# A change to a kernel

A Trainium2 kernel in raw Bass. Each change is traced through the code before it is run; then its result is given, and at the end why.

## The inputs

The reference program's inputs, by name, type and shape:

~~~text
x: float32 [16, 128, 144]
cond_1152: float32 [16, 144]
L0_cond_w_qkv: float32 [144, 432]
L0_cond_b_qkv: float32 [432]
L0_cond_w_proj: float32 [144, 144]
L0_cond_b_proj: float32 [144]
L0_cond_w_fc1: float32 [144, 576]
L0_cond_b_fc1: float32 [576]
L0_cond_w_fc2: float32 [576, 144]
L0_cond_b_fc2: float32 [144]
L0_cond_w_ada: float32 [144, 864]
L0_cond_b_ada: float32 [864]
~~~

## The kernel

This version passes the check below.

~~~python
from contextlib import ExitStack
import numpy as np
import concourse.bass as bass
from concourse import mybir
F32 = mybir.dt.float32
BF16 = mybir.dt.bfloat16
ACT = mybir.ActivationFunctionType
ALU = mybir.AluOpType
AX = mybir.AxisListType
B, N, D, H = 16, 128, 144, 16
HD = D // H
HID = 4 * D
P = 128
EPS = 1e-6
SCALE = float(HD) ** -0.5
LEFT = D - P
PARTS = 3
SPLIT_ROWS = 6 * LEFT
LROWS = SPLIT_ROWS + PARTS
GB = 2
GT = GB * N
GROUPS = B // GB
QKC = 3
QKR = 2 * D // QKC
PROD_ROWS = PARTS * PARTS * HD
MAX_ROW = 96
SROWS = MAX_ROW + PARTS
QUADS = H // 4
VW = HD + 1
SLOTS = 4
HCH = [(0, 128), (128, 128), (256, 128), (384, 96), (480, 96)]
NCH = len(HCH)
WCOLS = 3 * D + D + HID
C_V, C_P, C_F = 2 * D, 3 * D, 4 * D
BF16_ONES = float(np.array([0x3F803F80], np.uint32).view(np.float32)[0])
SPARE = 128
def build(nc, x, cond, w_all, w_fc2, w_ada, masks, out):
    ctx = ExitStack()
    with ctx:
        def sb(name, shape, dt=F32):
            return ctx.enter_context(nc.sbuf_tensor(name, shape, dt))
        def sem(name):
            return ctx.enter_context(nc.semaphore(name))
        bank = [ctx.enter_context(nc.psum_tensor(f"bank{i}", [P, 512], F32)) for i in range(8)]
        parts_d = nc.dram_tensor("parts_d", [B, PARTS + 2, HD, 2, H, N], BF16, kind="Internal").ap()
        left_d = nc.dram_tensor("left_d", [B, 4 * LEFT], F32, kind="Internal").ap()
        gate_d = nc.dram_tensor("gate_d", [B, 2 * D], F32, kind="Internal").ap()
        ident = sb("ident", [P, P])
        ident_b = sb("ident_b", [P, P], BF16)
        zeros = sb("zeros", [P, H])
        epsilon = sb("epsilon", [P, GB])
        mhalf = sb("mhalf", [P, B])
        msk = sb("msk", [LROWS, 2])
        wm = sb("wm", [P, WCOLS])
        wl = sb("wl", [LROWS, WCOLS], BF16)
        wlf = sb("wlf", [LROWS, WCOLS])
        wlr = sb("wlr", [LROWS, WCOLS])
        wlb = sb("wlb", [LROWS, WCOLS], BF16)
        w2 = sb("w2", [P, NCH, D])
        wa = sb("wa", [P, 6 * D])
        wal = sb("wal", [LEFT + 1, 6 * D])
        cs = sb("cs", [B, D])
        ce = sb("ce", [B, D])
        cr = sb("cr", [B, D])
        ct = sb("ct", [P, B])
        ctl = sb("ctl", [LEFT + 1, B])
        mod = sb("mod", [P, 4, B])
        left_r = sb("left_r", [B, 4 * LEFT])
        gate_r = sb("gate_r", [B, 2 * D])
        bl = sb("bl", [P, B, 4 * LEFT])
        gates = sb("gates", [P, B, 2 * D])
        xs = sb("xs", [P, B, D])
        x1 = sb("x1", [P, B, D])
        st = sb("st", [P, B, 6])
        mv = sb("mv", [P, B, 2])
        ve = sb("ve", [P, B])
        rs = sb("rs", [P, B])
        st2 = sb("st2", [P, 2, GB, 6])
        mv2 = sb("mv2", [P, 2, GB, 2])
        ve2 = sb("ve2", [P, 2, GB])
        rs2 = sb("rs2", [P, 2, GB])
        xn = sb("xn", [P, 2, GB, D])
        lm = sb("lm", [P, GB, LEFT])
        lv = sb("lv", [P, GB, LEFT])
        lr = sb("lr", [P, GB, LEFT])
        lt = sb("lt", [P, 2, GB, LROWS], BF16)
        ht = sb("ht", [P, 2, GT])
        hl = sb("hl", [LROWS, 2, GT], BF16)
        qkp = sb("qkp", [QKR, 2, PARTS, QKC, GT], BF16)
        qkr = sb("qkr", [QKR, 2, QKC, GT])
        v_all = sb("v_all", [P, B, H, VW])
        qt = sb("qt", [P, SLOTS, H * N], BF16)
        kt = sb("kt", [P, SLOTS, H * N], BF16)
        vt = sb("vt", [P, SLOTS, H, VW])
        nm = sb("nm", [P, 2, H])
        nmr = sb("nmr", [P, H])
        nmp = sb("nmp", [P, PARTS, H], BF16)
        nmt = sb("nmt", [PARTS * H, N], BF16)
        ex = sb("ex", [P, QUADS, 4 * N])
        ot = sb("ot", [P, QUADS * N])
        rd = sb("rd", [P, H])
        at = sb("at", [P, D])
        alr = sb("alr", [P, LEFT])
        alt = sb("alt", [P, LROWS], BF16)
        att = sb("att", [P, N])
        atl = sb("atl", [LROWS, N], BF16)
        pr = sb("pr", [P, D])
        hg = sb("hg", [P, 2, NCH, GT])
        fr = sb("fr", [P, 2, GB, D])
        yo = sb("yo", [P, 2, GB, D])
        passed = sem("passed")
        cond_in, wa_in, wm_in, wrest_in, wl_in, w2_in, x_in = (sem(n) for n in (
            "cond_in", "wa_in", "wm_in", "wrest_in", "wl_in", "w2_in", "x_in"))
        consts, ident_zero, cleared, set_by_dve = sem("consts"), sem("ident_zero"), sem("cleared"), sem("set_by_dve")
        silu_exp, silu_step, silu_ready = sem("silu_exp"), sem("silu_step"), sem("silu_ready")
        ct_turned, ct_copied, ada_done, mod_ready = sem("ct_turned"), sem("ct_copied"), sem("ada_done"), sem("mod_ready")
        rows_ready, rows_out, bl_in, gates_in = sem("rows_ready"), sem("rows_out"), sem("bl_in"), sem("gates_in")
        wl_step, wl_ready = sem("wl_step"), sem("wl_ready")
        stat_step, mv_ready, ve_ready, rs_ready = sem("stat_step"), sem("mv_ready"), sem("ve_ready"), sem("rs_ready")
        xn_ready = [sem("xn_ready0"), sem("xn_ready2")]
        left_step = [sem("left_step0"), sem("left_step2")]
        left_ready = [sem("left_ready0"), sem("left_ready2")]
        xt_done = [sem("xt_done0"), sem("xt_done2")]
        ht_ready = [sem("ht_ready0"), sem("ht_ready2")]
        hl_ready = [sem("hl_ready0"), sem("hl_ready2")]
        qk_done, hi_ready, rest_ready, mid_ready, lo_ready = (sem(n) for n in (
            "qk_done", "hi_ready", "rest_ready", "mid_ready", "lo_ready"))
        v_done, v_copied, ones_set = sem("v_done"), sem("v_copied"), sem("ones_set")
        parts_out = [sem(f"parts_out{p}") for p in range(2)]
        qk_in, v_in = ([sem(f"{n}{k}") for k in range(SLOTS)] for n in ("qk_in", "v_in"))
        max_in = sem("max_in")
        s_done, max_ready, nm_step, nm_ready = sem("s_done"), sem("max_ready"), sem("nm_step"), sem("nm_ready")
        nmt_done, nmt_copied = sem("nmt_done"), sem("nmt_copied")
        st_done, ex_ready, pv_done, ot_copied = sem("st_done"), sem("ex_ready"), sem("pv_done"), sem("ot_copied")
        on_done, rd_ready, at_ready = sem("on_done"), sem("rd_ready"), sem("at_ready")
        alt_step, alt_ready, att_done, att_copied = sem("alt_step"), sem("alt_ready"), sem("att_done"), sem("att_copied")
        proj_done, pr_ready, x1_ready = sem("proj_done"), sem("pr_ready"), sem("x1_ready")
        st2_done, mv2_ready, ve2_ready, rs2_ready = sem("st2_done"), sem("mv2_ready"), sem("ve2_ready"), sem("rs2_ready")
        f1_done, g_ready, f2_done, fr_ready, y_ready = (sem(n) for n in (
            "f1_done", "g_ready", "f2_done", "fr_ready", "y_ready"))
        y_out = [sem(f"y_out{p}") for p in range(2)]
        block = ctx.enter_context(nc.Block())
        x_tok = x.rearrange("b n d -> n b d")
        out_tok = out.rearrange("b n d -> n b d")
        def head(i, j):
            h = 4 * i + j
            return slice(h * N, (h + 1) * N)
        def units(engine, unit):
            unit(0, 0, 0)
            with engine.Fori(0, B // SLOTS - 1) as it:
                for k in range(SLOTS):
                    unit(SLOTS * it + 1 + k, 1 + k, it)
            for k in range(SLOTS - 1):
                unit(B - SLOTS + 1 + k, 1 + k, B // SLOTS - 1)
        def ahead(u, n):
            return not isinstance(u, int) or u + n < B
        @block.sync
        def _(sp):
            for s in (*parts_out, *y_out):
                sp.sem_inc(s, SPARE)
            sp.dma_start(cs[:, :], cond).then_inc(cond_in, 16)
            sp.dma_start(wa[:, :], w_ada[0:P, :]).then_inc(wa_in, 16)
            sp.dma_start(wal[:, :], w_ada[P:D + 1, :]).then_inc(wa_in, 16)
            for q in range(4):
                sp.dma_start(xs[:, 4 * q:4 * q + 4, :], x_tok[:, 4 * q:4 * q + 4, :]).then_inc(x_in, 16)
            sp.dma_start(msk[:, :], masks).then_inc(wl_in, 16)
            lrows, brow = w_all[P:D, :], w_all[D:D + 1, :]
            sp.dma_start(wlf[0:SPLIT_ROWS, :], bass.AP(tensor=lrows.tensor, offset=lrows.offset,
                         ap=[[0, 6], [WCOLS, LEFT], [1, WCOLS]])).then_inc(wl_in, 16)
            sp.dma_start(wlf[SPLIT_ROWS:LROWS, :], bass.AP(tensor=brow.tensor, offset=brow.offset,
                         ap=[[0, PARTS], [1, WCOLS]])).then_inc(wl_in, 16)
            sp.dma_start(wm[:, 0:C_P], w_all[0:P, 0:C_P]).then_inc(wm_in, 16)
            sp.wait_ge(rows_ready, 6)
            sp.dma_start(left_d, left_r[:, :]).then_inc(rows_out, 16)
            sp.dma_start(gate_d, gate_r[:, :]).then_inc(rows_out, 16)
            sp.wait_ge(rows_out, 32)
            sp.dma_start(bl[:, :, :], bass.AP(tensor=left_d.tensor, offset=left_d.offset,
                         ap=[[0, P], [1, B * 4 * LEFT]])).then_inc(bl_in, 16)
            sp.dma_start(wm[:, C_P:WCOLS], w_all[0:P, C_P:WCOLS]).then_inc(wrest_in, 16)
            sp.dma_start(gates[:, :, :], bass.AP(tensor=gate_d.tensor, offset=gate_d.offset,
                         ap=[[0, P], [1, B * 2 * D]])).then_inc(gates_in, 16)
            sp.dma_start(w2[:, 0:3, :], w_fc2[0:3 * P, :].rearrange("(c p) n -> p c n", p=P)).then_inc(w2_in, 16)
            sp.dma_start(w2[0:96, 3, :], w_fc2[HCH[3][0]:HCH[4][0], :]).then_inc(w2_in, 16)
            sp.dma_start(w2[0:97, 4, :], w_fc2[HCH[4][0]:HID + 1, :]).then_inc(w2_in, 16)
            def parts_store(g, p):
                sp.wait_ge(lo_ready, QKC * (g + 1) + SPARE)
                for b in range(GB):
                    dst = parts_d[bass.ds(g * GB + b, 1)].rearrange("o l (c e) a h t -> (e a h) (o l c) t", c=QKC)
                    src = qkp[:, p, :, :, b * N:(b + 1) * N].rearrange("p l c t -> p (l c) t")
                    sp.dma_start(dst[:, 0:PARTS * QKC], src).then_inc(parts_out[p], 16)
                    sp.dma_start(dst[:, PARTS * QKC:(PARTS + 2) * QKC], src[:, 0:2 * QKC]).then_inc(parts_out[p], 16)
            with sp.Fori(0, GROUPS // 2) as i:
                for p in range(2):
                    parts_store(2 * i + p, p)
            def qk_load(b, slot):
                k = parts_d[bass.ds(b, 1), 0:PARTS, :, 1].rearrange("o l d h t -> (o l d) (h t)")
                q = parts_d[bass.ds(b, 1), 0:PARTS, :, 0].rearrange("o l d h t -> (o l d) (h t)")
                row, block_of = 2 * H * N, HD * 2 * H * N
                for tile, a, rot in ((kt, k, 0), (qt, q, block_of)):
                    src = bass.AP(tensor=a.tensor, offset=a.offset, ap=[[row, PARTS * HD], [rot, PARTS], [1, H * N]])
                    sp.dma_start(tile[0:PROD_ROWS, slot, :], src).then_inc(qk_in[slot], 16)
            def v_load(b, slot):
                sp.dma_start(vt[:, slot], v_all[:, bass.ds(b, 1)].rearrange("p o h w -> p (o h) w")).then_inc(v_in[slot], 16)
            def max_load(b, slot):
                sp.wait_ge(nmt_copied, b + 1)
                sp.dma_start(qt[MAX_ROW:SROWS, slot, :], nmt[:, :]).then_inc(max_in, 16)
            for p in range(2):
                sp.wait_ge(parts_out[p], SPARE + 64 * GROUPS // 2)
            sp.wait_ge(cleared, 2)
            for b in range(3):
                qk_load(b, b)
            sp.wait_ge(v_copied, SPARE + GROUPS)
            for b in range(2):
                v_load(b, b)
            max_load(0, 0)
            def attention_loads(u, k, it):
                if ahead(u, 1):
                    max_load(u + 1, (k + 1) % SLOTS)
                if ahead(u, 2):
                    sp.wait_ge(pv_done, 4 * (u - 1) + SPARE)
                    sp.sem_inc(passed, 1)
                    v_load(u + 2, (k + 2) % SLOTS)
                if ahead(u, 3):
                    sp.wait_ge(st_done, 4 * u + SPARE)
                    sp.sem_inc(passed, 1)
                    qk_load(u + 3, (k + 3) % SLOTS)
            units(sp, attention_loads)
            with sp.Fori(0, GROUPS // 2) as i:
                for p in range(2):
                    g = 2 * i + p
                    sp.wait_ge(y_ready, GB * (g + 1) + SPARE)
                    sp.dma_start(out_tok[:, bass.ds(g * GB, GB), :], yo[:, p]).then_inc(y_out[p], 16)
            for p in range(2):
                sp.wait_ge(y_out[p], SPARE + 16 * GROUPS // 2)
        @block.gpsimd
        def _(pool):
            for s in (x1_ready, y_ready):
                pool.sem_inc(s, SPARE)
            nc.gpsimd.memset(ident[:, :], 0.0).then_inc(ident_zero, 1)
            nc.gpsimd.memset(ident_b[:, :], 0.0).then_inc(ident_zero, 1)
            pool.wait_ge(ident_zero, 2)
            for m in (ident, ident_b):
                nc.gpsimd.affine_select(out=m[:, :], in_=m[:, :], compare_op=ALU.not_equal, fill=1.0, base=0,
                                        pattern=[[-1, P]], channel_multiplier=1).then_inc(consts, 1)
            nc.gpsimd.memset(mhalf[:, :], -0.5).then_inc(ones_set, 1)
            nc.gpsimd.memset(zeros[:, :], 0.0).then_inc(ones_set, 1)
            nc.gpsimd.memset(epsilon[:, :], EPS).then_inc(ones_set, 1)
            nc.gpsimd.memset(lt[:, :, :, SPLIT_ROWS:LROWS], 1.0).then_inc(ones_set, 1)
            nc.gpsimd.memset(alt[:, SPLIT_ROWS:LROWS], 1.0).then_inc(ones_set, 1)
            nc.gpsimd.memset(v_all[:, :, :, HD:VW], 1.0).then_inc(ones_set, 1)
            pool.wait_ge(ones_set, 6)
            nc.gpsimd.memset(kt[64:MAX_ROW, :, :].bitcast(F32), 0.0).then_inc(cleared, 1)
            nc.gpsimd.memset(qt[64:MAX_ROW, :, :].bitcast(F32), 0.0).then_inc(cleared, 1)
            pool.wait_ge(cleared, 2)
            pool.wait_ge(mv_ready, B)
            nc.gpsimd.tensor_scalar(ve[:, :], mv[:, :, 1], EPS, None, ALU.add).then_inc(ve_ready, 1)
            pool.wait_ge(ve_ready, 1)
            pool.wait_ge(ones_set, 6)
            nc.gpsimd.tensor_tensor(rs[:, :], ve[:, :], mhalf[:, :], ALU.pow).then_inc(rs_ready, 1)
            def left_parts(ph, g, p):
                step = left_step[ph]
                shift, scale = 2 * ph * LEFT, (2 * ph + 1) * LEFT
                sh = bl[:, bass.ds(g * GB, GB), shift:shift + LEFT]
                L = lt[:, p, :, 0:SPLIT_ROWS].rearrange("p b (r w) -> p b r w", w=LEFT)
                a1 = L[:, :, 0]
                def times(v, r):
                    return v[:, :, None, :].to_broadcast([P, GB, r, LEFT])
                pool.wait_ge(xn_ready[ph], g + 1)
                nc.gpsimd.tensor_tensor(lm[:, :, :], xn[:, p, :, P:D], bl[:, bass.ds(g * GB, GB), scale:scale + LEFT],
                                        ALU.mult).then_inc(step, 1)
                pool.wait_ge(step, 4 * g + 1)
                nc.gpsimd.tensor_tensor(lv[:, :, :], lm[:, :, :], sh, ALU.add).then_inc(step, 1)
                nc.gpsimd.tensor_tensor(L[:, :, 0:3], times(lm, 3), times(sh, 3), ALU.add).then_inc(step, 1)
                pool.wait_ge(step, 4 * g + 3)
                nc.gpsimd.tensor_tensor(lr[:, :, :], lv[:, :, :], a1, ALU.subtract).then_inc(step, 1)
                nc.gpsimd.tensor_tensor(L[:, :, 3:5], times(lv, 2), times(a1, 2), ALU.subtract).then_inc(left_ready[ph], 1)
                pool.wait_ge(step, 4 * g + 4)
                pool.wait_ge(left_ready[ph], 2 * g + 1)
                nc.gpsimd.tensor_tensor(L[:, :, 5], lr[:, :, :], L[:, :, 3], ALU.subtract).then_inc(left_ready[ph], 1)
            pool.wait_ge(bl_in, 16)
            left_parts(0, 0, 0)
            left_parts(0, 1, 1)
            def pool_phase0(g, p):
                pool.wait_ge(xt_done[0], g + 1)
                left_parts(0, g + 2, p)
            with pool.Fori(0, GROUPS // 2 - 1) as i:
                for p in range(2):
                    pool_phase0(2 * i + p, p)
            def alt_parts(v, n):
                pool.wait_ge(at_ready, n + 1 + SPARE)
                pool.wait_ge(att_done, n + SPARE)
                la = alt[:, 0:SPLIT_ROWS].rearrange("p (r w) -> p r w", w=LEFT)
                nc.gpsimd.tensor_tensor(la[:, 0:3], v[:, None, :].to_broadcast([P, 3, LEFT]),
                                        zeros[:, None, :].to_broadcast([P, 3, LEFT]), ALU.add).then_inc(alt_step, 1)
                pool.wait_ge(alt_step, 2 * n + 1)
                nc.gpsimd.tensor_tensor(alr[:, :], v, la[:, 0], ALU.subtract).then_inc(alt_step, 1)
                nc.gpsimd.tensor_tensor(la[:, 3:5], v[:, None, :].to_broadcast([P, 2, LEFT]),
                                        la[:, 0:1].to_broadcast([P, 2, LEFT]), ALU.subtract).then_inc(alt_ready, 1)
                pool.wait_ge(alt_step, 2 * n + 2)
                pool.wait_ge(alt_ready, 2 * n + 1)
                nc.gpsimd.tensor_tensor(la[:, 5], alr[:, :], la[:, 3], ALU.subtract).then_inc(alt_ready, 1)
            def residual(n):
                pool.wait_ge(pr_ready, n + 1 + SPARE)
                nc.gpsimd.tensor_tensor(x1[:, bass.ds(n, 1)].rearrange("p o d -> p (o d)"), pr[:, :],
                                        xs[:, bass.ds(n, 1)].rearrange("p o d -> p (o d)"), ALU.add).then_inc(x1_ready, 1)
            def pool_attention(u, k, it):
                if isinstance(u, int) and u == 0:
                    return
                alt_parts(at[:, P:D], u - 1)
                residual(u - 1)
            units(pool, pool_attention)
            alt_parts(at[:, P:D], B - 1)
            residual(B - 1)
            def rstd2(g, p):
                pool.wait_ge(mv2_ready, GB * (g + 1))
                nc.gpsimd.tensor_tensor(ve2[:, p], mv2[:, p, :, 1], epsilon[:, :], ALU.add).then_inc(ve2_ready, 1)
                pool.wait_ge(ve2_ready, g + 1)
                nc.gpsimd.tensor_tensor(rs2[:, p], ve2[:, p], mhalf[:, 0:GB], ALU.pow).then_inc(rs2_ready, 1)
            def residual2(it, p):
                g = 2 * it + p
                for b in range(GB):
                    pool.wait_ge(fr_ready, GB * g + b + 1 + SPARE)
                    pool.wait_ge(y_out[p], 16 * it + SPARE)
                    nc.gpsimd.tensor_tensor(yo[:, p, b], fr[:, p, b],
                                            x1[:, bass.ds(g * GB + b, 1)].rearrange("p o d -> p (o d)"),
                                            ALU.add).then_inc(y_ready, 1)
            for g in range(2):
                rstd2(g, g)
                left_parts(1, g, g)
            with pool.Fori(0, GROUPS // 2 - 1) as i:
                for p in range(2):
                    g = 2 * i + p
                    rstd2(g + 2, p)
                    pool.wait_ge(xt_done[1], g + 1)
                    left_parts(1, g + 2, p)
                    residual2(i, p)
            for p in range(2):
                residual2(GROUPS // 2 - 1, p)
        @block.scalar
        def _(act):
            for s in (v_copied, ex_ready, ot_copied, att_copied, g_ready):
                act.sem_inc(s, SPARE)
            act.wait_ge(cond_in, 16)
            nc.scalar.activation(ce[:, :], cs[:, :], ACT.Exp, scale=-1.0).then_inc(silu_exp, 1)
            act.wait_ge(ada_done, 1)
            for q in range(4):
                nc.scalar.activation(mod[:, q, :], bank[2][:, q * B:(q + 1) * B], ACT.Copy, bias=float(q % 2))\
                    .then_inc(mod_ready, 1)
            def modulate(ph, g, p):
                act.wait_ge(xt_done[ph], g + 1)
                for b in range(GB):
                    s = bass.ds(g * GB + b, 1)
                    ins = nc.scalar.activation(ht[:, p, b * N:(b + 1) * N], bank[0][:, b * N:(b + 1) * N], ACT.Identity,
                                               bias=mod[:, 2 * ph, s], scale=mod[:, 2 * ph + 1, s])
                    ins.then_inc(ht_ready[ph], 1)
            act.wait_ge(mod_ready, 4)
            modulate(0, 0, 0)
            def act_phase0(it, p, last):
                g = 2 * it + p
                if not last:
                    modulate(0, g + 1, 1 - p)
                act.wait_ge(parts_out[p], 64 * it + SPARE)
                for c in range(QKC):
                    act.wait_ge(qk_done, QKC * g + c + 1)
                    nc.scalar.activation(qkp[:, p, 0, c, :], bank[2 + c][0:QKR, 0:GT], ACT.Copy).then_inc(hi_ready, 1)
                act.wait_ge(v_done, g + 1)
                nc.scalar.activation(v_all[:, bass.ds(g * GB, GB), :, 0:HD].rearrange("p b h d -> p (b h) d"),
                                     bank[5][:, 0:GB * D].rearrange("p (k d) -> p k d", d=HD),
                                     ACT.Copy).then_inc(v_copied, 1)
                for c in range(QKC):
                    act.wait_ge(rest_ready, QKC * g + c + 1 + SPARE)
                    nc.scalar.activation(qkp[:, p, 1, c, :], qkr[:, p, c, :], ACT.Copy).then_inc(mid_ready, 1)
            with act.Fori(0, GROUPS // 2 - 1) as i:
                for p in range(2):
                    act_phase0(i, p, False)
            act_phase0(GROUPS // 2 - 1, 0, False)
            act_phase0(GROUPS // 2 - 1, 1, True)
            def nmt_copy(b):
                act.wait_ge(nmt_done, b + 1)
                nc.scalar.activation(nmt[:, :], bank[6][0:PARTS * H, 2 * N:2 * N + N // 2].bitcast(BF16), ACT.Copy)\
                    .then_inc(nmt_copied, 1)
            nmt_copy(0)
            def att_copy(n):
                act.wait_ge(att_done, n + 1 + SPARE)
                act.wait_ge(proj_done, n + SPARE)
                nc.scalar.activation(att[:, :], bank[6][:, 0:N], ACT.Copy).then_inc(att_copied, 1)
                nc.scalar.activation(atl[:, :], bank[6][0:LROWS, N:N + N // 2].bitcast(BF16), ACT.Copy)\
                    .then_inc(att_copied, 1)
            def act_attention(u, k, it):
                for i in range(QUADS):
                    act.wait_ge(st_done, QUADS * u + i + 1 + SPARE)
                    act.wait_ge(pv_done, QUADS * (u - 1) + i + 1 + SPARE)
                    nc.scalar.activation(ex[:, i, :], bank[2 + i % 2][:, :], ACT.Exp, scale=SCALE).then_inc(ex_ready, 1)
                    if i == 0 and ahead(u, 1):
                        act.wait_ge(max_in, 16 * (u + 1))
                        nmt_copy(u + 1)
                if not (isinstance(u, int) and u == 0):
                    att_copy(u - 1)
                act.wait_ge(pv_done, QUADS * (u + 1) + SPARE)
                act.wait_ge(on_done, u + SPARE)
                nc.scalar.activation(ot[:, :], bank[4][:, :], ACT.Copy).then_inc(ot_copied, 1)
            units(act, act_attention)
            att_copy(B - 1)
            modulate(1, 0, 0)
            def act_mlp(g, p, last):
                for c, (_, m) in enumerate(HCH):
                    act.wait_ge(f1_done, NCH * g + c + 1)
                    act.wait_ge(f2_done, GB * (g - 1) + SPARE)
                    nc.scalar.activation(hg[0:m, p, c, :], bank[2 + c % 4][0:m, 0:GT], ACT.Gelu_apprx_tanh)\
                        .then_inc(g_ready, 1)
                    if c == 2 and not last:
                        modulate(1, g + 1, 1 - p)
            with act.Fori(0, GROUPS // 2 - 1) as i:
                for p in range(2):
                    act_mlp(2 * i + p, p, False)
            act_mlp(GROUPS - 2, 0, False)
            act_mlp(GROUPS - 1, 1, True)
        @block.vector
        def _(dve):
            for s in (lo_ready, rest_ready, pr_ready, at_ready, fr_ready):
                dve.sem_inc(s, SPARE)
            nc.vector.memset(bank[4][:, :], 0.0).then_inc(set_by_dve, 1)
            nc.vector.memset(ctl[:, :], 1.0).then_inc(silu_step, 1)
            nc.vector.memset(hg[96:97, :, NCH - 1, :], 1.0).then_inc(set_by_dve, 1)
            nc.vector.memset(kt[MAX_ROW:SROWS, :, :].bitcast(F32), BF16_ONES).then_inc(set_by_dve, 1)
            dve.wait_ge(silu_exp, 1)
            nc.vector.tensor_scalar(cr[:, :], ce[:, :], 1.0, None, ALU.add).then_inc(silu_step, 1)
            dve.wait_ge(silu_step, 2)
            nc.vector.reciprocal(ce[:, :], cr[:, :]).then_inc(silu_step, 1)
            dve.wait_ge(silu_step, 3)
            nc.vector.tensor_tensor(cr[:, :], cs[:, :], ce[:, :], ALU.mult).then_inc(silu_ready, 1)
            dve.wait_ge(ct_turned, 1)
            nc.vector.tensor_copy(ct[:, :], bank[0][:, 0:B]).then_inc(ct_copied, 1)
            nc.vector.tensor_copy(ctl[0:LEFT, :], bank[0][0:LEFT, B:2 * B]).then_inc(ct_copied, 1)
            dve.wait_ge(ada_done, 2)
            for f in range(2):
                src = bank[6 + f]
                left = 2 * f * LEFT
                nc.vector.tensor_copy(left_r[:, left:left + LEFT], src[0:B, P:D]).then_inc(rows_ready, 1)
                nc.vector.tensor_scalar(left_r[:, left + LEFT:left + 2 * LEFT], src[0:B, D + P:2 * D], 1.0, None,
                                        ALU.add).then_inc(rows_ready, 1)
                nc.vector.tensor_copy(gate_r[:, f * D:(f + 1) * D], src[0:B, 2 * D:3 * D]).then_inc(rows_ready, 1)
            for b in range(B):
                if b % 4 == 0:
                    dve.wait_ge(x_in, 64)
                nc.vector.bn_stats(st[:, b, :], xs[:, b, :]).then_inc(stat_step, 1)
            for b in range(B):
                dve.wait_ge(stat_step, b + 1)
                nc.vector.bn_aggr(mv[:, b, :], st[:, b, :]).then_inc(mv_ready, 1)
            def weight_parts(n, lo, hi):
                c = slice(lo, hi)
                nc.vector.tensor_copy(wlb[:, c], wlf[:, c]).then_inc(wl_step, 1)
                dve.wait_ge(wl_step, 3 * n + 1)
                nc.vector.scalar_tensor_tensor(out=wlr[:, c], in0=wlb[:, c], scalar=msk[:, 0:1], in1=wlf[:, c],
                                               op0=ALU.mult, op1=ALU.add).then_inc(wl_step, 1)
                dve.wait_ge(wl_step, 3 * n + 2)
                nc.vector.tensor_copy(wlb[:, c], wlr[:, c]).then_inc(wl_step, 1)
                dve.wait_ge(wl_step, 3 * n + 3)
                nc.vector.scalar_tensor_tensor(out=wl[:, c], in0=wlb[:, c], scalar=msk[:, 1:2], in1=wlr[:, c],
                                               op0=ALU.mult, op1=ALU.add).then_inc(wl_ready, 1)
            def normalise(ph, g, p):
                for b in range(GB):
                    s = bass.ds(g * GB + b, 1)
                    src = (xs, x1)[ph][:, s].rearrange("p o d -> p (o d)")
                    mean = mv[:, s, 0] if ph == 0 else mv2[:, p, b, 0:1]
                    rstd = rs[:, s] if ph == 0 else rs2[:, p, b:b + 1]
                    ins = nc.vector.tensor_scalar(xn[:, p, b, :], src, mean, rstd, ALU.subtract, ALU.mult)
                ins.then_inc(xn_ready[ph], 1)
            def left_copy(ph, g, p):
                dve.wait_ge(xt_done[ph], g + 1)
                nc.vector.tensor_copy(hl[:, p, :], bank[1][0:LROWS, 0:GT // 2].bitcast(BF16)).then_inc(hl_ready[ph], 1)
            dve.wait_ge(rs_ready, 1)
            normalise(0, 0, 0)
            normalise(0, 1, 1)
            dve.wait_ge(wl_in, 48)
            weight_parts(0, 0, C_P)
            weight_parts(1, C_P, WCOLS)
            left_copy(0, 0, 0)
            def dve_phase0(g, p, more, last):
                if more:
                    dve.wait_ge(xt_done[0], g + 1)
                    normalise(0, g + 2, p)
                if not last:
                    left_copy(0, g + 1, 1 - p)
                dve.wait_ge(lo_ready, QKC * (g - 1) + SPARE)
                for c in range(QKC):
                    dve.wait_ge(hi_ready, QKC * g + c + 1)
                    nc.vector.tensor_tensor(qkr[:, p, c, :], bank[2 + c][0:QKR, 0:GT], qkp[:, p, 0, c, :],
                                            ALU.subtract).then_inc(rest_ready, 1)
                for c in range(QKC):
                    dve.wait_ge(mid_ready, QKC * g + c + 1)
                    nc.vector.tensor_tensor(qkp[:, p, 2, c, :], qkr[:, p, c, :], qkp[:, p, 1, c, :],
                                            ALU.subtract).then_inc(lo_ready, 1)
            with dve.Fori(0, GROUPS // 2 - 1) as i:
                for p in range(2):
                    dve_phase0(2 * i + p, p, True, False)
            dve_phase0(GROUPS - 2, 0, False, False)
            dve_phase0(GROUPS - 1, 1, False, True)
            def negated_max(b, q, i):
                dve.wait_ge(s_done, QUADS * b + i + 1)
                nc.vector.tensor_reduce(nm[:, q, 4 * i:4 * i + 4], bank[i % 2][:, :].rearrange("p (h m) -> p h m", h=4),
                                        AX.X, ALU.max, negate=True).then_inc(max_ready, 1)
            def max_parts(b, q):
                dve.wait_ge(max_ready, QUADS * (b + 1))
                dve.wait_ge(nmt_done, b)
                nc.vector.tensor_copy(nmp[:, 0, :], nm[:, q, :]).then_inc(nm_step, 1)
                dve.wait_ge(nm_step, 3 * b + 1)
                nc.vector.tensor_tensor(nmr[:, :], nm[:, q, :], nmp[:, 0, :], ALU.subtract).then_inc(nm_step, 1)
                nc.vector.tensor_tensor(nmp[:, 1, :], nm[:, q, :], nmp[:, 0, :], ALU.subtract).then_inc(nm_step, 1)
                dve.wait_ge(nm_step, 3 * b + 3)
                nc.vector.tensor_tensor(nmp[:, 2, :], nmr[:, :], nmp[:, 1, :], ALU.subtract).then_inc(nm_ready, 1)
            for i in range(QUADS):
                negated_max(0, 0, i)
            max_parts(0, 0)
            for i in range(QUADS):
                negated_max(1, 1, i)
            heads = bank[5][:, :].rearrange("p (h w) -> p h w", h=H)
            def dve_denominators(n):
                dve.wait_ge(on_done, n + 1 + SPARE)
                nc.vector.reciprocal(rd[:, :], heads[:, :, HD]).then_inc(rd_ready, 1)
            def dve_divide(n):
                dve.wait_ge(rd_ready, n + 1)
                dve.wait_ge(att_done, n + SPARE)
                nc.vector.tensor_tensor(at[:, :].rearrange("p (h d) -> p h d", h=H), heads[:, :, 0:HD],
                                        rd[:, :, None].to_broadcast([P, H, HD]), ALU.mult).then_inc(at_ready, 1)
            def gate(n):
                dve.wait_ge(proj_done, n + 1 + SPARE)
                dve.wait_ge(x1_ready, n + SPARE)
                nc.vector.tensor_tensor(pr[:, :], bank[7][:, 0:D], gates[:, bass.ds(n, 1), 0:D].rearrange("p o d -> p (o d)"),
                                        ALU.mult).then_inc(pr_ready, 1)
            dve.wait_ge(gates_in, 16)
            def dve_attention(u, k, it):
                tail = not (isinstance(u, int) and u == 0)
                if ahead(u, 1):
                    max_parts(u + 1, (k + 1) % 2)
                if tail:
                    dve_denominators(u - 1)
                if ahead(u, 2):
                    negated_max(u + 2, k % 2, 0)
                if tail:
                    dve_divide(u - 1)
                if ahead(u, 2):
                    for i in range(1, QUADS):
                        negated_max(u + 2, k % 2, i)
                if tail:
                    gate(u - 1)
            units(dve, dve_attention)
            dve_denominators(B - 1)
            dve_divide(B - 1)
            gate(B - 1)
            def statistics2(g, p):
                for b in range(GB):
                    dve.wait_ge(x1_ready, GB * g + b + 1 + SPARE)
                    nc.vector.bn_stats(st2[:, p, b, :], x1[:, bass.ds(g * GB + b, 1)].rearrange("p o d -> p (o d)"))\
                        .then_inc(st2_done, 1)
                dve.wait_ge(st2_done, GB * (g + 1))
                dve.sem_inc(passed, 1)
                for b in range(GB):
                    nc.vector.bn_aggr(mv2[:, p, b, :], st2[:, p, b, :]).then_inc(mv2_ready, 1)
            def gate2(g, p):
                for b in range(GB):
                    dve.wait_ge(f2_done, GB * g + b + 1 + SPARE)
                    dve.wait_ge(y_ready, GB * (g - 1) + SPARE)
                    nc.vector.tensor_tensor(fr[:, p, b, :], bank[6 + b][:, 0:D],
                                            gates[:, bass.ds(g * GB + b, 1), D:2 * D].rearrange("p o d -> p (o d)"),
                                            ALU.mult).then_inc(fr_ready, 1)
            for g in range(2):
                statistics2(g, g)
            for g in range(2):
                dve.wait_ge(rs2_ready, g + 1)
                normalise(1, g, g)
            left_copy(1, 0, 0)
            def dve_mlp(g, p, more, last):
                if more:
                    statistics2(g + 2, p)
                    dve.wait_ge(rs2_ready, g + 3)
                    dve.wait_ge(xt_done[1], g + 1)
                    normalise(1, g + 2, p)
                if not last:
                    left_copy(1, g + 1, 1 - p)
                gate2(g, p)
            with dve.Fori(0, GROUPS // 2 - 1) as i:
                for p in range(2):
                    dve_mlp(2 * i + p, p, True, False)
            dve_mlp(GROUPS - 2, 0, False, False)
            dve_mlp(GROUPS - 1, 1, False, True)
        @block.tensor
        def _(pe):
            for s in (pv_done, st_done, on_done, att_done, proj_done, f2_done):
                pe.sem_inc(s, SPARE)
            pe.wait_ge(consts, 2)
            pe.wait_ge(silu_ready, 1)
            nc.tensor.transpose(bank[0][:, 0:B], cr[:, 0:P], ident[0:B, 0:B])
            nc.tensor.transpose(bank[0][0:LEFT, B:2 * B], cr[:, P:D], ident[0:B, 0:B]).then_inc(ct_turned, 1)
            pe.wait_ge(ct_copied, 2)
            pe.wait_ge(wa_in, 32)
            for n, q in enumerate((0, 1, 3, 4)):
                dst = bank[2][:, n * B:(n + 1) * B]
                nc.tensor.matmul(dst, wa[:, q * D:q * D + P], ct[:, :], start=True, stop=False)
                mm = nc.tensor.matmul(dst, wal[:, q * D:q * D + P], ctl[:, :], start=False, stop=True)
            mm.then_inc(ada_done, 1)
            for f in range(2):
                dst, c = bank[6 + f][0:B, 0:3 * D], slice(f * 3 * D, (f + 1) * 3 * D)
                nc.tensor.matmul(dst, ct[:, :], wa[:, c], start=True, stop=False)
                mm = nc.tensor.matmul(dst, ctl[:, :], wal[:, c], start=False, stop=True)
            mm.then_inc(ada_done, 1)
            def turn(ph, g, p):
                pe.wait_ge(xn_ready[ph], g + 1)
                for b in range(GB):
                    nc.tensor.transpose(bank[0][:, b * N:(b + 1) * N], xn[:, p, b, 0:P], ident[:, :])
                pe.wait_ge(left_ready[ph], 2 * (g + 1))
                parts = bank[1][0:LROWS, 0:GT // 2].bitcast(BF16)
                for b in range(GB):
                    mm = nc.tensor.transpose(parts[:, b * N:(b + 1) * N], lt[:, p, b, :], ident_b[:, :])
                mm.then_inc(xt_done[ph], 1)
            pe.wait_ge(ones_set, 6)
            turn(0, 0, 0)
            pe.wait_ge(wm_in, 16)
            pe.wait_ge(wl_ready, 2)
            pe.wait_ge(mod_ready, 4)
            pe.wait_ge(cleared, 2)
            pe.wait_ge(set_by_dve, 3)
            def pe_phase0(g, p, last):
                if not last:
                    pe.wait_ge(ht_ready[0], GB * (g + 1))
                    pe.wait_ge(hl_ready[0], g + 1)
                    turn(0, g + 1, 1 - p)
                else:
                    pe.wait_ge(ht_ready[0], GB * (g + 1))
                    pe.wait_ge(hl_ready[0], g + 1)
                for c in range(QKC):
                    pe.wait_ge(rest_ready, QKC * (g - 1) + c + 1 + SPARE)
                    w = slice(c * QKR, (c + 1) * QKR)
                    dst = bank[2 + c][0:QKR, 0:GT]
                    nc.tensor.matmul(dst, wm[:, w], ht[:, p, :], start=True, stop=False)
                    nc.tensor.matmul(dst, wl[:, w], hl[:, p, :], start=False, stop=True).then_inc(qk_done, 1)
                pe.wait_ge(v_copied, g + SPARE)
                for b in range(GB):
                    dst, t = bank[5][:, b * D:(b + 1) * D], slice(b * N, (b + 1) * N)
                    nc.tensor.matmul(dst, ht[:, p, t], wm[:, C_V:C_P], start=True, stop=False)
                    mm = nc.tensor.matmul(dst, hl[:, p, t], wl[:, C_V:C_P], start=False, stop=True)
                mm.then_inc(v_done, 1)
            with pe.Fori(0, GROUPS // 2 - 1) as i:
                for p in range(2):
                    pe_phase0(2 * i + p, p, False)
            pe_phase0(GROUPS - 2, 0, False)
            pe_phase0(GROUPS - 1, 1, True)
            def scores_q(b, slot, i):
                for j in range(4):
                    mm = nc.tensor.matmul(bank[i % 2][:, j * N:(j + 1) * N], qt[0:MAX_ROW, slot, head(i, j)],
                                          kt[0:MAX_ROW, slot, head(i, j)], start=True, stop=True)
                mm.then_inc(s_done, 1)
            def scores_k(slot, i):
                for j in range(4):
                    mm = nc.tensor.matmul(bank[2 + i % 2][:, j * N:(j + 1) * N], kt[0:SROWS, slot, head(i, j)],
                                          qt[0:SROWS, slot, head(i, j)], start=True, stop=True)
                mm.then_inc(st_done, 1)
            def values(slot, i):
                for j in range(4):
                    mm = nc.tensor.matmul(bank[4][32 * j:32 * j + VW, i * N:(i + 1) * N], vt[:, slot, 4 * i + j, :],
                                          ex[:, i, j * N:(j + 1) * N], start=True, stop=True)
                mm.then_inc(pv_done, 1)
            def turn_max():
                pe.sem_inc(passed, 1)
                nc.tensor.transpose(bank[6][0:PARTS * H, 2 * N:2 * N + N // 2].bitcast(BF16),
                                    nmp[:, :, :].rearrange("p l h -> p (l h)"), ident_b[:, :]).then_inc(nmt_done, 1)
            pe.wait_ge(cleared, 2)
            pe.wait_ge(set_by_dve, 3)
            for b in range(2):
                pe.wait_ge(qk_in[b], 32)
                for i in range(QUADS):
                    if b + i // 2 > 0:
                        pe.wait_ge(max_ready, QUADS * b + i - 1)
                    scores_q(b, b, i)
                if b == 0:
                    pe.wait_ge(nm_ready, 1)
                    turn_max()
            pe.wait_ge(rest_ready, QKC * GROUPS + SPARE)
            pe.wait_ge(v_copied, GROUPS + SPARE)
            def turn_result(n):
                pe.wait_ge(ot_copied, n + 1 + SPARE)
                pe.wait_ge(at_ready, n + SPARE)
                for i in range(QUADS):
                    mm = nc.tensor.transpose(bank[5][:, i * N:(i + 1) * N], ot[:, i * N:(i + 1) * N], ident[:, :])
                mm.then_inc(on_done, 1)
            def turn_back(n):
                pe.wait_ge(at_ready, n + 1 + SPARE)
                pe.wait_ge(alt_ready, 2 * (n + 1))
                nc.tensor.transpose(bank[6][:, 0:N], at[:, 0:P], ident[:, :])
                nc.tensor.transpose(bank[6][0:LROWS, N:N + N // 2].bitcast(BF16), alt[:, :], ident_b[:, :])\
                    .then_inc(att_done, 1)
            def project(n):
                pe.wait_ge(att_copied, 2 * (n + 1) + SPARE)
                pe.wait_ge(pr_ready, n + SPARE)
                nc.tensor.matmul(bank[7][:, 0:D], att[:, :], wm[:, C_P:C_F], start=True, stop=False)
                nc.tensor.matmul(bank[7][:, 0:D], atl[:, :], wl[:, C_P:C_F], start=False, stop=True).then_inc(proj_done, 1)
            def pe_attention(u, k, it):
                tail = not (isinstance(u, int) and u == 0)
                k2 = (k + 2) % SLOTS
                def keys(i):
                    pe.wait_ge(ex_ready, QUADS * u + i - 1 + SPARE)
                    scores_k(k % SLOTS, i)
                def pv(i):
                    pe.wait_ge(ex_ready, QUADS * u + i + 1 + SPARE)
                    values(k % SLOTS, i)
                def queries(i):
                    if ahead(u, 2):
                        pe.wait_ge(max_ready, QUADS * (u + 2) + i - 1)
                        scores_q(u + 2, k2, i)
                pe.wait_ge(max_in, 16 * (u + 1))
                keys(0)
                keys(1)
                if ahead(u, 1):
                    pe.wait_ge(nm_ready, u + 2)
                    pe.wait_ge(att_copied, 2 * (u - 1) + SPARE)
                    turn_max()
                if tail:
                    turn_result(u - 1)
                if ahead(u, 2):
                    pe.wait_ge(qk_in[k2], 32 * (it + 1 + (k + 2) // SLOTS))
                queries(0)
                pe.wait_ge(v_in[k % SLOTS], 16 * (it + 1 + k // SLOTS))
                pe.wait_ge(ot_copied, u + SPARE)
                pv(0)
                keys(2)
                queries(1)
                pv(1)
                keys(3)
                if tail:
                    if ahead(u, 1):
                        pe.wait_ge(nmt_copied, u + 2)
                    turn_back(u - 1)
                queries(2)
                pv(2)
                queries(3)
                pv(3)
                if tail:
                    project(u - 1)
            pe.wait_ge(wrest_in, 16)
            units(pe, pe_attention)
            turn_result(B - 1)
            turn_back(B - 1)
            project(B - 1)
            turn(1, 0, 0)
            pe.wait_ge(w2_in, 48)
            pe.wait_ge(pr_ready, B + SPARE)
            def pe_mlp(g, p, last):
                def hidden(c):
                    before = NCH * g if c == 0 else NCH * g + 1 if c == 4 else NCH * (g - 1) + c + 1
                    pe.wait_ge(g_ready, before + SPARE)
                    h0, m = HCH[c]
                    w = slice(C_F + h0, C_F + h0 + m)
                    dst = bank[2 + c % 4][0:m, 0:GT]
                    nc.tensor.matmul(dst, wm[:, w], ht[:, p, :], start=True, stop=False)
                    nc.tensor.matmul(dst, wl[:, w], hl[:, p, :], start=False, stop=True).then_inc(f1_done, 1)
                pe.wait_ge(ht_ready[1], GB * (g + 1))
                pe.wait_ge(hl_ready[1], g + 1)
                for c in range(3):
                    hidden(c)
                if not last:
                    turn(1, g + 1, 1 - p)
                hidden(3)
                hidden(4)
                for b in range(GB):
                    pe.wait_ge(fr_ready, GB * (g - 1) + b + 1 + SPARE)
                    for c, (_, m) in enumerate(HCH):
                        rows = m + (c == NCH - 1)
                        if b == 0:
                            pe.wait_ge(g_ready, NCH * g + c + 1 + SPARE)
                        mm = nc.tensor.matmul(bank[6 + b][:, 0:D], hg[0:rows, p, c, b * N:(b + 1) * N],
                                              w2[0:rows, c, :], start=(c == 0), stop=(c == NCH - 1))
                    mm.then_inc(f2_done, 1)
            with pe.Fori(0, GROUPS // 2 - 1) as i:
                for p in range(2):
                    pe_mlp(2 * i + p, p, False)
            pe_mlp(GROUPS - 2, 0, False)
            pe_mlp(GROUPS - 1, 1, True)
def part_masks():
    part = np.array([n for m in range(PARTS) for n in range(PARTS - m) for _ in range(LEFT)] + list(range(PARTS)))
    return np.stack([-(part > 0).astype(np.float32), -(part > 1).astype(np.float32)], axis=1)
def kernel(x, cond_1152, L0_cond_w_qkv, L0_cond_b_qkv, L0_cond_w_proj, L0_cond_b_proj, L0_cond_w_fc1,
           L0_cond_b_fc1, L0_cond_w_fc2, L0_cond_b_fc2, L0_cond_w_ada, L0_cond_b_ada):
    from concourse import bacc
    from concourse.bass_utils import run_bass_kernel_spmd
    def with_bias(w, b):
        return np.concatenate([np.asarray(w), np.asarray(b)[None]], axis=0)
    qkv = with_bias(L0_cond_w_qkv, L0_cond_b_qkv)
    qk = qkv[:, 0:2 * D].reshape(D + 1, 2, H, QKC, HD // QKC).transpose(0, 3, 4, 1, 2).reshape(D + 1, 2 * D)
    arrays = {
        "x": np.asarray(x),
        "cond": np.asarray(cond_1152),
        "w_all": np.concatenate([qk, qkv[:, 2 * D:], with_bias(L0_cond_w_proj, L0_cond_b_proj),
                                 with_bias(L0_cond_w_fc1, L0_cond_b_fc1)], axis=1),
        "w_fc2": with_bias(L0_cond_w_fc2, L0_cond_b_fc2),
        "w_ada": with_bias(L0_cond_w_ada, L0_cond_b_ada),
        "masks": part_masks(),
    }
    arrays = {f"in_{k}": np.ascontiguousarray(a) for k, a in arrays.items()}
    nc = bacc.Bacc("TRN2", target_bir_lowering=False, num_devices=1)
    args = [nc.dram_tensor(k, a.shape, mybir.dt.from_np(a.dtype), kind="ExternalInput").ap() for k, a in arrays.items()]
    args.append(nc.dram_tensor("out_x", (B, N, D), F32, kind="ExternalOutput").ap())
    build(nc, *args)
    result = run_bass_kernel_spmd(nc, [arrays], core_ids=[0])
    return result.results[0]["out_x"]
~~~

## The check

Each version is built for the chip and then run in the instruction-level simulator with its race detector on. The run must end, and the outputs must be finite and agree with the reference within bounds. A version can fail by a data race, a semaphore race, a deadlock, NaN or inf, wrong values, a read of memory that it has not written, or a refusal by the build. The simulator fills memory that was never written with NaN and refuses most reads of bytes that still belong to an earlier tile. The race detector takes semaphore waits and drains, with what follows from them, as order. Queue order serves between TensorE's matmuls and transposes, except in the row-tile case below; on another engine it does not order a compute instruction's write after an earlier compute instruction's read, whatever the distance. It also counts as data races, when nothing orders them, two engines on one PSUM bank and 32-partition quadrant, reads included; two matmuls from different row tiles of one tiling mode into one bank and quadrant; and two Pool instructions in which different Q7 cores both read or both write the same 16 partitions, the cores being counted from each operand's start partition. A wait on an engine's compute instruction covers its earlier compute instructions. Most reads of SBUF or PSUM bytes last written under another tensor's name are refused, padding included.

## Change 1, to the kernel above

~~~diff
--- before.py
+++ after.py
@@ -288,7 +288,7 @@
                     pool_phase0(2 * i + p, p)
             def alt_parts(v, n):
                 pool.wait_ge(at_ready, n + 1 + SPARE)
-                pool.wait_ge(att_done, n + SPARE)
+                pool.wait_ge(att_done, 2 * n + SPARE)
                 la = alt[:, 0:SPLIT_ROWS].rearrange("p (r w) -> p r w", w=LEFT)
                 nc.gpsimd.tensor_tensor(la[:, 0:3], v[:, None, :].to_broadcast([P, 3, LEFT]),
                                         zeros[:, None, :].to_broadcast([P, 3, LEFT]), ALU.add).then_inc(alt_step, 1)
@@ -381,9 +381,10 @@
                     .then_inc(nmt_copied, 1)
             nmt_copy(0)
             def att_copy(n):
-                act.wait_ge(att_done, n + 1 + SPARE)
+                act.wait_ge(att_done, 2 * n + 1 + SPARE)
                 act.wait_ge(proj_done, n + SPARE)
                 nc.scalar.activation(att[:, :], bank[6][:, 0:N], ACT.Copy).then_inc(att_copied, 1)
+                act.wait_ge(att_done, 2 * (n + 1) + SPARE)
                 nc.scalar.activation(atl[:, :], bank[6][0:LROWS, N:N + N // 2].bitcast(BF16), ACT.Copy)\
                     .then_inc(att_copied, 1)
             def act_attention(u, k, it):
@@ -391,7 +392,7 @@
                     act.wait_ge(st_done, QUADS * u + i + 1 + SPARE)
                     act.wait_ge(pv_done, QUADS * (u - 1) + i + 1 + SPARE)
                     nc.scalar.activation(ex[:, i, :], bank[2 + i % 2][:, :], ACT.Exp, scale=SCALE).then_inc(ex_ready, 1)
-                    if i == 0 and ahead(u, 1):
+                    if i == 1 and ahead(u, 1):
                         act.wait_ge(max_in, 16 * (u + 1))
                         nmt_copy(u + 1)
                 if not (isinstance(u, int) and u == 0):
@@ -514,13 +515,14 @@
             max_parts(0, 0)
             for i in range(QUADS):
                 negated_max(1, 1, i)
+            max_parts(1, 1)
             heads = bank[5][:, :].rearrange("p (h w) -> p h w", h=H)
             def dve_denominators(n):
                 dve.wait_ge(on_done, n + 1 + SPARE)
                 nc.vector.reciprocal(rd[:, :], heads[:, :, HD]).then_inc(rd_ready, 1)
             def dve_divide(n):
                 dve.wait_ge(rd_ready, n + 1)
-                dve.wait_ge(att_done, n + SPARE)
+                dve.wait_ge(att_done, 2 * n + SPARE)
                 nc.vector.tensor_tensor(at[:, :].rearrange("p (h d) -> p h d", h=H), heads[:, :, 0:HD],
                                         rd[:, :, None].to_broadcast([P, H, HD]), ALU.mult).then_inc(at_ready, 1)
             def gate(n):
@@ -531,17 +533,13 @@
             dve.wait_ge(gates_in, 16)
             def dve_attention(u, k, it):
                 tail = not (isinstance(u, int) and u == 0)
-                if ahead(u, 1):
-                    max_parts(u + 1, (k + 1) % 2)
                 if tail:
                     dve_denominators(u - 1)
-                if ahead(u, 2):
-                    negated_max(u + 2, k % 2, 0)
-                if tail:
                     dve_divide(u - 1)
                 if ahead(u, 2):
-                    for i in range(1, QUADS):
+                    for i in range(QUADS):
                         negated_max(u + 2, k % 2, i)
+                    max_parts(u + 2, k % 2)
                 if tail:
                     gate(u - 1)
             units(dve, dve_attention)
@@ -685,8 +683,10 @@
                 mm.then_inc(on_done, 1)
             def turn_back(n):
                 pe.wait_ge(at_ready, n + 1 + SPARE)
+                nc.tensor.transpose(bank[6][:, 0:N], at[:, 0:P], ident[:, :]).then_inc(att_done, 1)
+            def turn_back_parts(n):
                 pe.wait_ge(alt_ready, 2 * (n + 1))
-                nc.tensor.transpose(bank[6][:, 0:N], at[:, 0:P], ident[:, :])
+                pe.sem_inc(passed, 1)
                 nc.tensor.transpose(bank[6][0:LROWS, N:N + N // 2].bitcast(BF16), alt[:, :], ident_b[:, :])\
                     .then_inc(att_done, 1)
             def project(n):
@@ -710,12 +710,12 @@
                 pe.wait_ge(max_in, 16 * (u + 1))
                 keys(0)
                 keys(1)
+                if tail:
+                    turn_result(u - 1)
                 if ahead(u, 1):
                     pe.wait_ge(nm_ready, u + 2)
                     pe.wait_ge(att_copied, 2 * (u - 1) + SPARE)
                     turn_max()
-                if tail:
-                    turn_result(u - 1)
                 if ahead(u, 2):
                     pe.wait_ge(qk_in[k2], 32 * (it + 1 + (k + 2) // SLOTS))
                 queries(0)
@@ -733,6 +733,8 @@
                 queries(2)
                 pv(2)
                 queries(3)
+                if tail:
+                    turn_back_parts(u - 1)
                 pv(3)
                 if tail:
                     project(u - 1)
@@ -740,6 +742,7 @@
             units(pe, pe_attention)
             turn_result(B - 1)
             turn_back(B - 1)
+            turn_back_parts(B - 1)
             project(B - 1)
             turn(1, 0, 0)
             pe.wait_ge(w2_in, 48)
~~~

### Trace

1. Hunks in order.
 - Pool `alt_parts`: `att_done` target n becomes 2n (guards `alt`).
 - ACT `att_copy`: first wait is 2n+1, and a second wait of 2(n+1) goes before the `atl` copy (bank 6, `att`, `atl`).
 - ACT `nmt_copy(u+1)` moves from after ex 0 to after ex 1 (bank 6, `nmt`).
 - DVE preamble gains `max_parts(1, 1)` (`nm`, `nmr`, `nmp`).
 - `dve_divide` waits for `att_done` 2n.
 - `dve_attention`: `max_parts(u+1)` at the top becomes `max_parts(u+2)` after the four `negated_max`; the divide moves earlier.
 - PE `turn_back` is split. The first transpose now increments `att_done`; `turn_back_parts` waits for `alt_ready`, increments `passed`, and does the second transpose.
 - PE `turn_result` moves ahead of `turn_max`.
 - `turn_back_parts` is called after `queries(3)` and once in the epilogue.

2. Counts of `att_done`. PE now adds 2 per n. After `turn_back(0)` the value is 129, after `turn_back_parts(0)` 130. ACT for n=0 waits for 129 then 130; for n=7, 143 then 144; for n=15, 159 then 160. Pool and DVE wait for 2n+128, which is the parts transpose of n-1. All increments come from PE in order, so no other increment can meet a wait.

3. Does the moved `max_parts` stall? Preamble: `max_parts(1,1)` needs `max_ready` 8 and `nmt_done` 1. PE's preamble runs `turn_max()` after b=0, and its b=1 queries wait for at most `max_ready` 4+3-1=6, so both values arrive. PE u=0 `turn_max` needs `nm_ready` 2, now given by the preamble. DVE u=0 then does `negated_max(2,..)` and `max_parts(2,0)`, needing `max_ready` 12 and `nmt_done` 2; the latter is PE's u=0 `turn_max`, issued before its queries. At u=7 PE needs `nm_ready` 9, from `max_parts(8)` in DVE u=6. At u=14 it needs 16, from `max_parts(15)` in DVE u=13. These close.

4. Reuse of `nm`, `nmr`, `nmp`. DVE order does not protect a write after a read. Before `max_parts(b)` writes `nmr`, it waits for `max_ready` 4(b+1), whose last increment follows all of `max_parts(b-1)`, so those reads are covered. `negated_max(3,1,..)` overwrites `nm[:,1]`, read by `max_parts(1,1)`; the wait for `max_ready` 12 inside `max_parts(2,0)` covers that read. `nmp` is guarded against PE by `nmt_done` b. Slot `k % 2` equals the parity of u in every unit.

5. Could the moved `nmt_copy` hang? At u=1 ACT does ex 0 and ex 1, then needs `max_in` 32 and `nmt_done` 3. PE has issued keys 0 and 1; `turn_result(0)` needs `ot_copied` 129, from the end of ACT u=0; `turn_max` needs `att_copied` 128. The transpose comes. `keys(2)` needs `ex_ready` 4u+1, already given. `turn_back(0)` needs `nmt_copied` 3, given after ex 1. No cycle.

6. Could the split `turn_back` hang? At u=1 ACT after ex 3 needs `att_done` 129, then 130. `turn_back_parts(0)` precedes `pv(3)` and needs `alt_ready` 2, from Pool `alt_parts(0)`, which needs `at_ready` 129 and `att_done` 128. `queries(2)` and `queries(3)` need `max_ready` 13 and 14 (4·3+1, 4·3+2), from `negated_max(3,1,0)` and `(3,1,1)`, which follow the divide. ACT's `pv_done` wait comes after `att_copy`. Everything proceeds.

7. Bank 6 between PE and ACT at u=1. ACT's reads of the `nmt` columns come before `turn_back(0)` by `pe.wait_ge(nmt_copied, u + 2)`. `turn_max` is placed after `att_copied` 2(u-1), so it follows the copies of u-2. Those two are ordered.

8. What of the two halves of the split? ACT, once `att_done` reaches 129 (and `proj_done` 128), runs `activation(att[:, :], bank[6][:, 0:N])`, reading partitions 0..127 of bank 6. PE then writes `bank[6][0:LROWS, N:N + N // 2]`, with LROWS = 6·16+3 = 99 partitions, all four quadrants of the same bank. Columns differ, but the check counts bank and quadrant, and the Trainium skill's PSUM page says a TensorE write against a ScalarE read there is a collision even on disjoint columns.

9. Does any wait order them? For write after read, PE would need a wait derived from the `att` copy. Between `turn_back(0)` and `turn_back_parts(0)` it waits for `max_ready` (DVE), `ex_ready` 4u+3 for `pv(2)` (ex 2, before the copy in ACT's queue), and `alt_ready` (Pool). Pool's increment derives from `at_ready` and `att_done` 128; DVE's negated maxima derive from `s_done`. None descends from ACT's `att` copy. `pe.sem_inc(passed, 1)` waits for nothing. `att_copied` for n=0 is first awaited in `project(0)`, afterwards. For read after write, ACT would need `att_done` 130 before the `att` copy; it waits only for 129, and the 130 wait follows. The suspicion stands.

10. Was it ordered before? Both transposes preceded the only increment, so both ACT copies came after both writes. The split removed exactly that.

11. Timing. ACT reaches the copy after ex 3, whose scores come from `keys(3)`, just before `turn_back`; PE meanwhile does queries and one value group. The two can overlap, and the detector needs only the missing order. The epilogue has it again: `turn_back(B-1)` and `turn_back_parts(B-1)` are adjacent, with nothing from ACT between.

12. Remaining places. `at` is overwritten after `att_done` 2n, which follows `turn_back_parts(n-1)`; that waited for `alt_ready` 2n, so Pool's reads of `at` are covered too. `alt` is likewise guarded. `turn_result` before `turn_max` touches bank 5 only and keeps its `at_ready` wait. No operand changes shape or memory.

13. Weighing: no deadlock, count error or stale read was found. The unordered pair on bank 6, a ScalarE read of `att` columns against TensorE's parts transpose, is present for every n from unit 1 on. A data race is the expected first failure.

Verdict before the run: it fails with a data race (chance of passing: 4 in 100).

### Result

The version failed with a data race.

~~~text
PsumBankConflict: PSUM bank conflict (core 0): Activation READ(bank6) and the earlier PE WRITE(bank6) both use PSUM bank 6, partitions 0-31, and nothing orders them: the earlier instruction is PE instruction #259 and engine Activation is only synchronized with PE instructions through #246.
Prior Instruction I-2748 :  PE Matmult out=[dt.bfloat16@bank6_set+256:[[1024, 99], [1, 128]]] in=[dt.bfloat16@ident_b_set:[[128, 128], [1, 128]], dt.bfloat16@alt_set:[[99, 128], [1, 99]]] start_tensor_calc=True stop_tensor_calc=True is_transpose=True tile_size=(128, 128) tile_position=(0, 0)  update:S[att_done]++1
Current Instruction I-1140 : ACT Activation wait:S[proj_done]>=R[Activation_tmp_1137] out=[dt.float32@att_set:[[128, 128], [1, 128]]] in=[dt.float32@bank6_set:[[512, 128], [1, 128]], 0, 1, 0] func=ActivationFunctionType.Copy  update:S[att_copied]++1
~~~

## Trying a fix

Steps 8 and 9 found this: PE #259 (I-2748) is the 99-row `alt` transpose, and Activation's I-1140, the `att` copy, is synchronized only through #246. PE must wait for that copy, `att_copied` 2n+1, inside `turn_back_parts`, which serves both callers and preserves the split.

~~~diff
--- before.py
+++ after.py
@@ -687,4 +687,5 @@
             def turn_back_parts(n):
                 pe.wait_ge(alt_ready, 2 * (n + 1))
+                pe.wait_ge(att_copied, 2 * n + 1 + SPARE)
                 pe.sem_inc(passed, 1)
                 nc.tensor.transpose(bank[6][0:LROWS, N:N + N // 2].bitcast(BF16), alt[:, :], ident_b[:, :])\
~~~

The second transpose now follows the `att` read. For n=0 PE waits for 129; ACT's first copy raises it, needing `att_done` 129 and `proj_done` 128, both available earlier. The second copy raises 130 only after the second transpose. The new risk is a cycle through ACT, but ex 3 needs `keys(3)` and older `pv_done` counts, all issued before this wait. In the epilogue the target is 159. A hidden second fault remains possible, though none was found. Chance of passing: 90 in 100.

The patched version passed the check.

The run confirms that PE's wait for the first copy removes the conflict without a deadlock; the patched version was not run on a chip. This is a cure that keeps the split. It gives up the overlap of the parts transpose, and of `pv(3)` behind it, with the `att` copy. "PE must wait" is too strong: ACT's first copy waiting for 2n+2 would also order the pair.

## Why change 1 failed

The deciding rule, bank and quadrant rather than address, is in the check and the Trainium skill's PSUM page. Before the change, both transposes stood before one `.then_inc(att_done, 1)`, and ACT waited for `n + 1 + SPARE`, so both writes were finished before either copy. On a chip an overlap raises the collision error and can corrupt the read, by the same page; whether these two overlap there is not run.

The trace in hindsight. The forecast was right. Steps 8 and 9 decided it, and step 10 names the lost protection. The message reports the read-after-write side that step 9 describes.
Step 6 is false in "ACT's `pv_done` wait comes after `att_copy`": the loop before it also waits for `pv_done`, up to 4(u-1)+4 = 4u plus SPARE. Those values come from the previous unit's value groups, so no cycle arises; only the wait for 4(u+1) follows `att_copy`.

To carry over. When one semaphore increment after two TensorE writes is split so that another engine may read the first result early, check whether the second write and that read share a PSUM bank and any 32-partition quadrant, even at other columns. If they do, the two must be ordered, for example by a wait on either side, or the second write moved to another bank or quadrant.
